# A change to a kernel

A Trainium2 kernel in Tile for eight cores. Each change is traced through the code before it is run; then its result is given, and at the end why.

## The inputs

From the reference program:

~~~python
kernel_name = 'mk_vit_tower_postln_d1_tok_img768_r4_76e0e3'
~~~

The reference program's inputs, by name, type and shape, before any split over the cores:

~~~text
x: bfloat16 [64, 3, 112, 112]
L0_tok_W: bfloat16 [192, 768]
L0_attn_w_attn: bfloat16 [192, 576]
L0_attn_b_attn: bfloat16 [576]
L0_attn_w_proj: bfloat16 [192, 192]
L0_attn_b_proj: bfloat16 [192]
L0_attn_rel_emb: bfloat16 [511, 16]
L0_ffn_Wg: bfloat16 [8, 192]
L0_ffn_bg: bfloat16 [8]
L0_ffn_Wqkv: bfloat16 [576, 192]
L0_ffn_bqkv: bfloat16 [576]
L0_ffn_Wproj: bfloat16 [192, 192]
L0_ffn_bproj: bfloat16 [192]
L0_ffn_A: bfloat16 [8, 16, 192]
L0_ffn_ba: bfloat16 [8, 16]
L0_ffn_Bm: bfloat16 [8, 576, 16]
L0_ffn_bb: bfloat16 [8, 576]
~~~

## The kernel

This version passes the check below.

~~~python
import numpy as np
import ml_dtypes
import concourse.bass as bass
import concourse.tile as tile
from concourse import mybir
from concourse.libnrt import PhysicalAddress, get_dma_mask_from_physical, logical_to_physical_core_id
BF = mybir.dt.bfloat16
F16 = mybir.dt.float16
F32 = mybir.dt.float32
ACTF = mybir.ActivationFunctionType
ALU = mybir.AluOpType
AX = mybir.AxisListType
T = 49
NP = 4
W = 64
NT = 8 * W
BIG = -1.0e30
ORDER = """
WM7 XR00 XR01 XP00 XP01 XE002 XE001 WT0 XE010 XE000 WT1 XR11 XE012 ED02 XE011 XR10 WE1:A XP11 WE0:D XP10 XE111
ED10 EM0 XE101 XE110 XE100 XE112 XE102 EM1 EE0:D EL0 QD000 Q00 EE1:A KW QD010 Q01 EL1 Qk00:A KX Qw00:A QD020
Qd00:D Q02 Qv01:A Qv00:A Qk01:D Qp00:P SA00 Qw02:A Qw01:D PC Qv02:A Qd01:D KY Qk02:D SB00 Qp01:D TM000 PCf:A
Sn00 PA Qp02:P QD030 Q03 PCe:D Sd00 Qd02:P SA01 Qv03:A PAe:D TT00 Qk03:D Qw03:D SB01 E00 Te00 Qp03:D PB Qd03:D
Sn01 Y00 PBe:A TM010 PD Sd01 Yl00 SA02 Yx00 PDe0:A SB02 Yy00 TT01 Sn02 PDe1:A Z00 Sd02 SA03 Te01 Zs00 SB03 E01
Zm00 Sn03 Y01 Zl00 TM020 Zx00 Yl01 TT02 Zh00 Yx01 Sd03 UD00 U0 Te02 E02 Yy01 Uh0:D Z01 Ul0 Y02 UD11 Zs01 Yl02
G0 Zm01 TM031 Yx02 Ga0 Zl01 Gb0 TT03 Zx01 Yy02 Gx0 Zh01 Z02 Gk0 Te03 Gr0 U1 Gw0 E03 Zs02 Uh1:A Gz0 Y03 Ul1 H0
Yl03 Zm02 G1 Hb0:D Yx03 Ha0:D Zl02 Ga1 Yy03 UD22 Zx02 Gb1 Zh02 Gx1 Z03 Gk1 U2 Gr1 Zs03 UD31 Uh2:A Gw1 Zm03 Gz1
Zl03 Ul2 H1 Zx03 Zh03 G2 Hb1:A Ha1:A Ga2 U3 Gb2 QD101 Uh3:A Q10 Gx2 Ul3 Gk2 G3 Gr2 Qk10:A QD111 Gw2 Ga3 Qv10:A
Q11 Gz2 Qd10:P Qw10:A Gb3 Qp10:D Gx3 H2 Gk3 Qk11:A Gr3 SA10 Gw3 Hb2:A Qp11:P Qd11:D Ha2:A TM100 SB10 Qv11:A Gz3
QD120 Q12 Qw11:A Sn10 H3 Qk12:A Sd10 SA11 Hb3:A SB11 Qd12:D Qp12:P Ha3:A TT10 Qw12:A Sn11 Qv12:A QD130 Q13 Te10
Sd11 SA12 Qk13:A TM110 SB12 TT11 Qv13:A Qd13:D Qw13:A Sn12 E11 Te11 E10 Y10 Qp13:D SA13 Sd12 Yl10 TM120 Y11
Yx10 SB13 TT12 Yl11 Yy10 Yx11 Sn13 Z10 Te12 E12 Yy11 Sd13 Y12 TM130 Z11 Zs10 Yl12 TT13 Zm10 Yx12 Zs11 Zl10 Yy12
Zx10 E13 Zm11 Te13 Zh10 O0 Z12 Zl11 Zs12 Y13 Zx11 Zm12 Zh11 O1 Yl13 Zl12 Yx13 Zx12 Yy13 Zh12 O2 Z13 Zs13 Zm13
Zl13 Zx13 Zh13 O3
"""
def input_shard_spec():
    return {"x": (("core_a", "core_b", "hbm"), None, None, None)}
def _consts():
    p = np.arange(128)
    ident = np.eye(128, dtype=np.float32)
    half = p // 64
    tok = p % 64
    ok = tok < T
    obd = ((half[:, None] == half[None, :]) & ok[:, None] & ok[None, :]).astype(np.float32)
    c = np.arange(32)
    obd32 = ((half[:, None] == (c // 16)[None, :]) & ok[:, None]).astype(np.float32)
    j = np.arange(T)
    i2 = ((tok[:, None] == j[None, :])).astype(np.float32)
    mask_s = np.where(j[None, :] > np.minimum(tok, T - 1)[:, None], BIG, 0.0).astype(np.float32)
    mask_t = np.where((tok[:, None] > j[None, :]) & ok[:, None], BIG, 0.0).astype(np.float32)
    slot_img = (p // 16) % 2
    sel = np.stack([(slot_img == 0), (slot_img == 1)], 1).astype(np.float32)
    mv4 = np.stack([((p // 16) % 4 == v) for v in range(4)], 1).astype(np.float32)
    parts = [("ident", ident), ("mv4", mv4), ("i2", i2), ("mask_s", mask_s), ("mask_t", mask_t), ("obd", obd),
             ("obd32", obd32), ("sel", sel)]
    offs, o = {}, 0
    for n, a in parts:
        offs[n] = (o, a.shape[1])
        o += a.shape[1]
    o += o % 2
    blob = np.zeros((128, o), np.float32)
    for n, a in parts:
        blob[:, offs[n][0]:offs[n][0] + a.shape[1]] = a
    return blob.astype(ml_dtypes.bfloat16), offs
def _ap(t, dims, offset=0):
    a = t
    return bass.AP(tensor=a.tensor, offset=a.offset + offset, ap=[list(a.ap[0])] + [list(d) for d in dims])
def kernel(tc: tile.TileContext, ins: dict, outs: list) -> None:
    nc = tc.nc
    out = outs[0]
    PE, ACT, DVE, POOL = nc.tensor, nc.scalar, nc.vector, nc.gpsimd
    blob, offs = _consts()
    cdram = nc.inline_tensor(blob, name="kconst")
    def cp(eng, o, i):
        if eng is ACT:
            ACT.copy(out=o, in_=i)
        else:
            eng.tensor_copy(out=o, in_=i)
    import contextlib
    with contextlib.ExitStack() as es:
        es.enter_context(nc.allow_low_precision("16-bit matmul operands"))
        wp = es.enter_context(tc.tile_pool(name="w", bufs=1))
        sb = es.enter_context(tc.tile_pool(name="sb", bufs=4))
        ps = es.enter_context(tc.tile_pool(name="ps", bufs=1, space=bass.MemoryType.PSUM))
        def bank(name):
            return ps.tile([128, 512], F32, tag="mm", bufs=4, name=name)
        def two(tag, name, dt=F32):
            return ps.tile([128, 2, 512 if dt is F32 else 1024], dt, tag=tag, name=name)
        ACT.preload_act_table_set("natural_log_exp_and_others")
        xs = wp.tile([84, 2, 1792], BF, name="xs")
        xv = ins["x"][:, :, :, :].flatten().rearrange("(h p f) -> p h f", h=2, p=84)
        ws = wp.tile([96, 2, 768], BF, name="ws")
        cs = wp.tile([128, blob.shape[1] - 128], BF, name="cs")
        idt = wp.tile([128, 128], BF, name="idt")
        wa = wp.tile([97, 2, 576], BF, name="wa")
        wa1 = wp.tile([97, 2, 2, 64], BF, name="wa1")
        rel = wp.tile([128, 16, 16], BF, name="rel")
        eb = [wp.tile([97, 192], BF, name=f"eb{a}") for a in range(2)]
        wqx = wp.tile([64, 9, 224], BF, name="wqx")
        las = wp.tile([128, 192], BF, name="las")
        wgs = wp.tile([8, 192], BF, name="wgs")
        bmx = wp.tile([64, 8, 9, 16], BF, name="bmx")
        bmr = wp.tile([64, 9, 96], BF, name="bmr")
        wq2 = wp.tile([128, 2, 576], BF, name="wq2")
        wg2 = wp.tile([97, 2, 136], BF, name="wg2")
        bm2 = wp.tile([104, 576], BF, name="bm2")
        wps = wp.tile([96, 2, 192], BF, name="wps")
        rv = ins["L0_attn_rel_emb"][0:T - 1, :]
        bmv = ins["L0_ffn_Bm"][:, :, :]
        SP = nc.sync
        zz = wp.tile([128, 512], BF, name="zz")
        wpj = [wp.tile([128, 2, 3, 192], BF, name=f"wpj{a}") for a in range(2)]
        DVE.memset(zz[:], 0.0)
        POOL.memset(rel[:], 0.0)
        POOL.memset(wpj[0][:], 0.0)
        SP.dma_start(out=xs[:, 0, :], in_=xv[:, 0, :])
        nc.scalar.dma_start(out=idt[:], in_=cdram[:, 0:128])
        SP.dma_start(out=ws[:], in_=ins["L0_tok_W"][:, :].rearrange("(c p) d -> p c d", p=96))
        nc.scalar.dma_start(out=xs[:, 1, :], in_=xv[:, 1, :])
        SP.dma_start(out=wa[0:96, :, :], in_=ins["L0_attn_w_attn"][:, :].rearrange("(c p) o -> p c o", p=96))
        nc.scalar.dma_start(out=wa[96:97, 0, :], in_=ins["L0_attn_b_attn"][:].unsqueeze(0))
        SP.dma_start(out=cs[:], in_=cdram[:, 128:])
        SP.dma_start(out=rel[1:T, 4:16, :],
                     in_=bass.AP(tensor=rv.tensor, offset=rv.offset, ap=[[16, T - 1], [0, 12], [1, 16]]))
        SP.dma_start(out=eb[0][96:97, :], in_=ins["L0_attn_b_proj"][:].unsqueeze(0))
        SP.dma_start(out=wqx[:, :, 0:192], in_=ins["L0_ffn_Wqkv"][:, :].rearrange("(k p) c -> p k c", p=64))
        SP.dma_start(out=las[:], in_=ins["L0_ffn_A"][:, :, :].rearrange("e r c -> (e r) c"))
        SP.dma_start(out=wgs[:], in_=ins["L0_ffn_Wg"][:, :])
        SP.dma_start(out=bmx[:].rearrange("p e k r -> p (e k) r"),
                     in_=bass.AP(tensor=bmv.tensor, offset=bmv.offset, ap=[[16, 64], [1024, 72], [1, 16]]))
        for v in range(4):
            for ii in range(2):
                r = 32 * v + 16 * ii
                SP.dma_start(out=wpj[0][r:r + 16, ii, :, :],
                             in_=ins["L0_attn_w_proj"][:, :].rearrange("(g p) c -> p g c", p=64)[16 * v:16 * v + 16, :, :])
        SP.dma_start(out=wps[:], in_=ins["L0_ffn_Wproj"][:, :].rearrange("(k p) c -> p k c", p=96))
        SP.dma_start(out=wg2[96:97, 0, 0:8], in_=ins["L0_ffn_bg"][:].unsqueeze(0))
        SP.dma_start(out=wg2[96:97, 0, 8:136], in_=ins["L0_ffn_ba"][:, :].rearrange("e r -> (e r)").unsqueeze(0))
        bq = ins["L0_ffn_bqkv"][:]
        bb = ins["L0_ffn_bb"][:, :]
        for rows, dst, src, n in ((1, wq2[96:97, 0, :], bq, 0), (8, bm2[96:104, :], bb, 576)):
            for c0, o0, step, wd in ((0, 0, 192, 128), (256, 128, 192, 64)):
                SP.dma_start(out=dst[:, c0:c0 + 2 * wd].rearrange("p (a b) -> p a b", a=2),
                             in_=bass.AP(tensor=src.tensor, offset=src.offset + o0,
                                         ap=[[n or 576, rows], [step, 2], [1, wd]]))
            SP.dma_start(out=dst[:, 384:576],
                         in_=bass.AP(tensor=src.tensor, offset=src.offset + 384, ap=[[n or 576, rows], [1, 192]]))
        SP.dma_start(out=eb[1][96:97, :], in_=ins["L0_ffn_bproj"][:].unsqueeze(0))
        def C(n, rows=128):
            o, w = offs[n]
            return cs[0:rows, o - 128:o - 128 + w]
        hT = [wp.tile([128, 2, NT], F16, name=f"hT{a}") for a in range(2)]
        hlo = [wp.tile([96, 2, NT], F16, name=f"hlo{a}") for a in range(2)]
        hwT = wp.tile([104, NT], F16, name="hwT")
        qq = [wp.tile([128, 2, 4, 2 * W], F16, name=f"qq{p}") for p in range(NP)]
        vb = [wp.tile([128, 12, 32], F16, name=f"vb{p}") for p in range(NP)]
        yT = [wp.tile([128, 168], F16, name=f"yT{p}") for p in range(NP)]
        eps = wp.tile([128, 1], F32, name="eps")
        idf = wp.tile([128, 128], F32, name="idf")
        id16 = wp.tile([128, 128], F16, name="id16")
        wT = wp.tile([128, 6, 192], BF, name="wT")
        xT = wp.tile([128, 2, 2, 3, 4 * W], BF, name="xT")
        wpp = wp.tile([96, 24, 2, 16], BF, name="wpp")
        otile = wp.tile([128, NP, 192], BF, name="otile")
        mx = wp.tile([128, 4, 2, T], F16, name="mx")
        i2x = wp.tile([128, T, 12], BF, name="i2x")
        sel32 = wp.tile([128, 2], F32, name="sel32")
        p64 = lambda v: v.rearrange("p (n t) -> p n t", t=W)[:, :, T:W]
        for p in range(NP):
            DVE.memset(vb[p][:], 0.0)
        DVE.memset(hT[0][96:97, 0, :], 1.0)
        POOL.memset(p64(hlo[0][:].rearrange("p c t -> p (c t)")), 0.0)
        POOL.memset(p64(hT[0][0:96, :, :].rearrange("p c t -> p (c t)")), 0.0)
        for p in range(NP):
            POOL.memset(p64(qq[p][:].rearrange("p g v t -> p (g v t)")), 0.0)
            POOL.memset(yT[p][:, 147:168], 0.0)
        POOL.memset(eps[:], 1e-5)
        POOL.tensor_copy(out=wa1[0:96, :, :, :],
                         in_=wa[0:96, :, 0:384].rearrange("p c (a b) -> p c a b", a=2)[:, :, :, 128:192])
        POOL.tensor_copy(out=wa1[96:97, 0, :, :],
                         in_=wa[96:97, 0, 0:384].rearrange("p (a b) -> p a b", a=2)[:, :, 128:192])
        POOL.tensor_copy(out=mx[:], in_=C("mv4").unsqueeze(2).unsqueeze(3).broadcast_to([128, 4, 2, T]))
        POOL.tensor_copy(out=i2x[:], in_=C("i2").unsqueeze(2).broadcast_to([128, T, 12]))
        POOL.tensor_copy(out=sel32[:], in_=C("sel"))
        POOL.tensor_copy(out=idf[:], in_=idt[:])
        POOL.tensor_copy(out=id16[:], in_=idt[:])
        POOL.memset(hT[1][96:97, 0, :], 1.0)
        for t in eb:
            POOL.memset(t[0:96, 96:192], 0.0)
            POOL.tensor_copy(out=t[0:96, 0:96], in_=idt[0:96, 0:96])
        def KW():
            POOL.tensor_copy(out=wqx[:, :, 192:224].rearrange("p k (e r) -> p k e r", e=2),
                             in_=bmx[:, 0:2, :, :].rearrange("p e k r -> p k e r"))
        def KX():
            POOL.tensor_copy(out=bmr[:].rearrange("p k (e r) -> p k e r", e=6),
                             in_=bmx[:, 2:8, :, :].rearrange("p e k r -> p k e r"))
        def KY():
            POOL.tensor_copy(out=wpp[:], in_=wps[:].rearrange("p k c -> p (k c)").rearrange(
                "p (n d) -> p n d", d=16).unsqueeze(2).broadcast_to([96, 24, 2, 16]))
        def toks(v, i0, n):
            return v[:, i0 * W:(i0 + n) * W].rearrange("p (i t) -> p i t", i=n)[:, :, 0:T]
        def sl(p):
            return slice(2 * p * W, (2 * p + 2) * W)
        def mm(o, lhsT, rhs, start=False, stop=False):
            PE.matmul(o, lhsT=lhsT, rhs=rhs, start=start, stop=stop, skip_group_check=True)
        def mk(n, dt=F32):
            return ps.tile([128, 512 if dt is F32 else 1024], dt, tag="mm", bufs=4, name=n)
        live = {}
        def WM(n):
            w_ps = mk("warm")
            for i in range(n):
                mm(w_ps[:], zz[:, 0:128], zz[:], True, True)
        def DU():
            WM(1)
        def XR(h, q):
            xr = live["xr", h, q] = sb.tile([84, 7, 8, 16], BF, name="xr")
            cp((DVE, ACT)[q], xr[:], xs[:, h, q * 896:q * 896 + 896].rearrange("p (y w z) -> p w y z", y=8, w=7))
        def XP(h, q):
            xr = live["xr", h, q]
            x_ps = live["x", h, q] = two(("S", "ST")[q], "xps", BF)[:, 0, :] if h else mk("xps", BF)[:]
            for w in range(7):
                PE.transpose(x_ps[:, w * 84:w * 84 + 84], xr[:, w, :, :].rearrange("p y z -> p (y z)"), idt[0:84, 0:84])
        def XE(h, q, c):
            src = _ap(live["x", h, q], [[21, 4], [1, 7], [84, 7]], offset=c * 7)
            dst = xT[:, h, q, c, :].rearrange("p (b t) -> p b t", t=W)[:, :, 0:T].rearrange("p b (y x) -> p b y x", y=7)
            cp((ACT, DVE)[q], dst, src)
        def WT(u):
            wt_ps = live["w", u] = mk("wtps", BF)[:, 0:576].rearrange("p (k c) -> p k c", k=3)
            for k in range(3):
                for c in range(2):
                    kk = u * 3 + k
                    PE.transpose(wt_ps[:, k, c * 96:(c + 1) * 96], ws[:, c, kk * 128:(kk + 1) * 128], idt[0:96, 0:96])
        def WE(u, eng):
            cp(eng, wT[:, u * 3:u * 3 + 3, :], live["w", u])
        def fill(t, n):
            for i in range(n):
                mm(t[:], zz[:, 0:128], zz[:], True, True)
        def ED(h, n):
            fill(live.setdefault(("h", h), mk("hps")), n)
        def EM(h):
            h_ps = live["h", h]
            for m in range(2):
                n = 0
                for c in range(3):
                    for q in range(2):
                        mm(h_ps[0:96, m * 196:m * 196 + 196], wT[:, c * 2 + q, m * 96:(m + 1) * 96],
                           toks(xT[:, h, q, c, :], 0, 4), n == 0 and m == 0, n == 5)
                        n += 1
        def hview(t, h):
            return t[0:96, :, 4 * h * W:4 * (h + 1) * W].rearrange("p c (i t) -> p c i t", t=W)[:, :, :, 0:T]
        def EE(h, eng):
            cp(eng, hview(hT[0], h), live["h", h][0:96, 0:392].rearrange("p (c i t) -> p c i t", c=2, t=T))
        def EL(h):
            DVE.tensor_tensor(out=hview(hlo[0], h), in0=live["h", h][0:96, 0:392].rearrange("p (c i t) -> p c i t", c=2, t=T),
                              in1=hview(hT[0], h), op=ALU.subtract)
        qdst = {0: 0, 1: 64, 3: 128, 4: 192, 2: 256, 5: 320, 6: 384, 7: 448, 8: 512}
        def PA():
            t_ps = live["pa"] = mk("wqps", BF)
            for k in range(9):
                PE.transpose(t_ps[0:96, qdst[k]:qdst[k] + 64], wqx[:, k, 0:96], idt[0:64, 0:64])
        def PAe(eng):
            cp(eng, wq2[0:96, 0, :], live["pa"][0:96, 0:576])
        def PB():
            t_ps = live["pb"] = mk("wqps", BF)
            for k in range(9):
                PE.transpose(t_ps[:, qdst[k]:qdst[k] + 64], wqx[:, k, 96:224], idt[0:64, 0:64])
        def PBe(eng):
            cp(eng, wq2[:, 1, :], live["pb"][:, 0:576])
        def PC():
            t_ps = live["pc"] = mk("bmps", BF)
            for k in range(9):
                PE.transpose(t_ps[0:96, qdst[k]:qdst[k] + 64], bmr[:, k, :], idt[0:64, 0:64])
            g = t_ps[0:96, 576:848].rearrange("p (c o) -> p c o", c=2)
            for c in range(2):
                PE.transpose(g[:, c, 8:136], las[:, c * 96:(c + 1) * 96], idt[:])
            for c in range(2):
                PE.transpose(g[:, c, 0:8], wgs[:, c * 96:(c + 1) * 96], idt[0:8, 0:8])
        def PCe(eng):
            cp(eng, wg2[0:96, :, :], live["pc"][0:96, 576:848].rearrange("p (c o) -> p c o", c=2))
        def PCf(eng):
            cp(eng, bm2[0:96, :], live["pc"][0:96, 0:576])
        def PD():
            t_ps = live["pd"] = mk("wpps", BF)
            for g in range(3):
                for k in range(2):
                    PE.transpose(t_ps[:, g * 192 + k * 96:g * 192 + (k + 1) * 96],
                                 wpp[:, k * 12 + g * 4:k * 12 + g * 4 + 4, :, :].rearrange("p n i d -> p (n i d)"),
                                 idt[0:96, 0:96])
        def PDe(ii, eng):
            src = live["pd"][:, 0:576].rearrange("p (g c) -> p g c", g=3)
            if eng is ACT:
                ACT.activation(out=wpj[1][:, ii, :, :], in_=src, func=ACTF.Copy, scale=sel32[:, ii:ii + 1])
            else:
                DVE.tensor_scalar(out=wpj[1][:, ii, :, :], in0=src, scalar1=sel32[:, ii:ii + 1], scalar2=None,
                                  op0=ALU.mult)
        qks, pts, h2s, tgs, dds, yzs = {}, {}, {}, {}, {}, {}
        def Q(a, p):
            h = hT[a]
            m_ps = live["q", p]
            t0 = toks(h[0:97, 0, :], 2 * p, 2)
            t1 = toks(h[0:(128 if a else 96), 1, :], 2 * p, 2)
            for u in range(3):
                o = m_ps[:, u * 2 * T:(u + 1) * 2 * T]
                if a:
                    mm(o, wq2[0:97, 0, u * 128:u * 128 + 128], t0, u == 0)
                    mm(o, wq2[:, 1, u * 128:u * 128 + 128], t1)
                    mm(o, bm2[:, u * 128:u * 128 + 128], toks(hwT[:], 2 * p, 2), False, True)
                else:
                    w0 = wa1[0:97, 0, :, :].rearrange("p a b -> p (a b)") if u == 2 else wa[0:97, 0, u * 192:u * 192 + 128]
                    w1 = wa1[0:96, 1, :, :].rearrange("p a b -> p (a b)") if u == 2 else wa[0:96, 1, u * 192:u * 192 + 128]
                    mm(o, w0, t0, u == 0)
                    mm(o, w1, t1, False, u == 0)
                    if u:
                        mm(o, rel[:].rearrange("p s d -> p (s d)")[:, (64 if u == 1 else 0):(192 if u == 1 else 128)],
                           idt[:, 0:T].unsqueeze(1).broadcast_to([128, 2, T]), False, True)
            v_ps = m_ps[:, 6 * T:6 * T + 192]
            if a:
                mm(v_ps, h[0:97, 0, sl(p)], wq2[0:97, 0, 384:576])
                mm(v_ps, h[:, 1, sl(p)], wq2[:, 1, 384:576])
                mm(v_ps, hwT[:, sl(p)], bm2[:, 384:576], False, True)
            else:
                mm(v_ps, h[0:97, 0, sl(p)], wa[0:97, 0, 384:576])
                mm(v_ps, h[0:96, 1, sl(p)], wa[0:96, 1, 384:576], False, True)
        def QD(a, p, n):
            live["q", p] = mk("qkv")
            fill(live["q", p], n)
        def Qk(a, p, eng):
            qk = qks[a, p] = sb.tile([128, 3, 2, T], F16, name="qk")
            cp(eng, qk[:], live["q", p][:, 0:6 * T].rearrange("p (u i t) -> p u i t", u=3, t=T))
        def Qm(eng, a, p, g, r):
            o = qq[p][128 - r:128, g, :, :].rearrange("p v (i t) -> p v i t", t=W)[:, :, :, 0:T]
            eng.tensor_tensor(out=o, in0=qks[a, p][0:r, 2 * g, :, :].unsqueeze(1).broadcast_to([r, 4, 2, T]),
                              in1=mx[0:r, :, :, :], op=ALU.mult)
        def Qd(a, p, eng):
            Qm(eng, a, p, 0, 128)
        def Qp(a, p, eng):
            Qm(eng, a, p, 1, 64)
        def Qv(a, p, eng):
            cp(eng, vb[p][0:T, :, 0:16], live["q", p][0:T, 6 * T:6 * T + 192].rearrange("p (h d) -> p h d", d=16))
        def Qw(a, p, eng):
            cp(eng, vb[p][64:64 + T, :, 16:32],
               live["q", p][64:64 + T, 6 * T:6 * T + 192].rearrange("p (h d) -> p h d", d=16))
        groups = ((64, 0, 0, 1), (64, 1, 1, 2), (0, 0, 2, 0))
        def blk(t, pos):
            b, c = pos // 2, (pos % 2) * 256
            return t[:, b, c:c + 196]
        def all3(t):
            return _ap(t[:, 0, :], [[256, 3], [1, 196]])
        def causal(t, name):
            for r0, pos in ((64, 0), (0, 2), (64, 1)):
                for ii in range(2):
                    r = slice(r0, r0 + 64)
                    mm(blk(t, pos)[64 * ii:64 * ii + 64, :], idt[r, r],
                       C(name)[r, :].unsqueeze(1).broadcast_to([64, 4, T]), pos != 1)
        def kof(a, p, r0, g, ii):
            return qks[a, p][r0:r0 + 64, 1 + g, ii, :]
        def SA(a, p):
            s_ps = live["s"] = two("S", "s_ps")
            if a == 0:
                causal(s_ps, "mask_s")
            heads(a, p, (groups[0], groups[2]))
        def SB(a, p):
            heads(a, p, (groups[1],))
        def heads(a, p, gs):
            s_ps = live["s"]
            for v in range(4):
                for r0, g, pos, grp in gs:
                    for ii in range(2):
                        mm(blk(s_ps, pos)[64 * ii:64 * ii + 64, v * T:v * T + T],
                           qq[p][r0:r0 + 64, g, v, ii * W:ii * W + W], kof(a, p, r0, g, ii),
                           a == 1 and v == 0 and pos != 1, True)
        def Sn(a, p):
            nm = live["nm", p] = sb.tile([128, 12], BF, name="nm")
            DVE.tensor_reduce(out=nm[:].rearrange("p (g v) -> p g v", g=3),
                              in_=all3(live["s"]).rearrange("p g (v j) -> p g v j", v=4),
                              axis=AX.X, op=ALU.max, negate=True)
        def Sd(a, p):
            nm = live["nm", p]
            dd = dds[a, p] = sb.tile([128, T, 12], BF, name="dd")
            DVE.tensor_tensor(out=dd[:], in0=i2x[:], in1=nm[:].unsqueeze(1).broadcast_to([128, T, 12]), op=ALU.mult)
        def TM(a, p, nd):
            t_ps = live["t"] = two("ST", "t_ps")
            for i in range(nd):
                mm(t_ps[:, 1, 256:512], zz[:, 0:128], zz[:, 0:256], True, True)
            if a == 0:
                causal(t_ps, "mask_t")
        def TT(a, p):
            t_ps = live["t"]
            for pos in (0, 1, 2):
                mm(blk(t_ps, pos), C("obd"), dds[a, p][:, :, pos * 4:pos * 4 + 4].rearrange("p i h -> p h i"),
                   a == 1 and pos != 1)
            for gs in ((groups[0], groups[2]), (groups[1],)):
                for r0, g, pos, grp in gs:
                    for ii in range(2):
                        mm(blk(t_ps, pos)[64 * ii:64 * ii + T, :], kof(a, p, r0, g, ii),
                           qq[p][r0:r0 + 64, g, :, ii * W:ii * W + T], False, True)
        def Te(a, p):
            t_ps = live["t"]
            pt = pts[a, p] = sb.tile([128, 3, 4, T], F16, name="pt")
            ACT.activation(out=pt[:].rearrange("p g v i -> p g (v i)"), in_=all3(t_ps), func=ACTF.Exp, scale=0.25)
        def E(a, p):
            yz = yzs[a, p] = mk("yz")
            z_ps = yz[:, 294:486]
            mm(z_ps, hT[a][0:97, 0, sl(p)], eb[a][:], True)
            mm(z_ps[:, 96:192], hT[a][0:96, 1, sl(p)], idt[0:96, 0:96])
            if a == 0:
                for c in range(2):
                    mm(z_ps[:, c * 96:c * 96 + 96], hlo[0][:, c, sl(p)], idt[0:96, 0:96])
        def Y(a, p):
            pt, y_ps = pts[a, p], yzs[a, p][:, 0:294]
            for r0, g, pos, grp in groups:
                for v in range(4):
                    mm(y_ps[32 * v:32 * v + 32, pos * T:pos * T + T], vb[p][:, 4 * grp + v, :], pt[:, pos, v, :],
                       False, True)
            for v in range(4):
                mm(y_ps[32 * v:32 * v + 32, 147:294], C("obd32"), pt[:, :, v, :], False, True)
        def Yl(a, p):
            rs = live["rs", p] = sb.tile([128, 147], F32, name="rs")
            ACT.activation(out=rs[:], in_=yzs[a, p][:, 147:294], func=ACTF.Ln)
        def Yx(a, p):
            rs = live["rs", p]
            ACT.activation(out=rs[:], in_=rs[:], func=ACTF.Exp, scale=-1.0)
        def Yy(a, p):
            DVE.tensor_tensor(out=yT[p][:, 0:147], in0=yzs[a, p][:, 0:147], in1=live["rs", p][:], op=ALU.mult)
        def Z(a, p):
            z_ps = yzs[a, p][:, 294:486]
            for r0, g, pos, grp in groups:
                for ii in range(2):
                    mm(z_ps[64 * ii:64 * ii + 64, :], yT[p][:, pos * T:pos * T + 64], wpj[a][:, ii, grp, :],
                       False, pos == 2)
        def Zs(a, p):
            st6 = live["st6", p] = sb.tile([128, 6], F32, name="st6")
            DVE.bn_stats(out=st6[:], in_=yzs[a, p][:, 294:486])
        def Zm(a, p):
            mv = live["mv", p] = sb.tile([128, 2], F32, name="mv")
            DVE.bn_aggr(out=mv[:], in_=live["st6", p][:])
        def Zl(a, p):
            rstd = live["rstd", p] = sb.tile([128, 1], F32, name="rstd")
            ACT.activation(out=rstd[:], in_=live["mv", p][:, 1:2], func=ACTF.Ln, bias=eps[:], scale=1.0)
        def Zx(a, p):
            rstd = live["rstd", p]
            ACT.activation(out=rstd[:], in_=rstd[:], func=ACTF.Exp, scale=-0.5)
        def Zh(a, p):
            z_ps, mv, rstd = yzs[a, p][:, 294:486], live["mv", p], live["rstd", p]
            if a == 0:
                h2 = h2s[p] = sb.tile([128, 192], F32, name="h2")
                ho = h2[:]
            else:
                ho = otile[:, p, :]
            DVE.tensor_scalar(out=ho, in0=z_ps, scalar1=mv[:, 0:1], scalar2=rstd[:], op0=ALU.subtract, op1=ALU.mult)
        def UD(p, n):
            tgs[p] = mk("tg")
            fill(tgs[p], n)
        def U(p):
            tg = tgs[p]
            x_ps = tg[0:96, 0:256].rearrange("p (c t) -> p c t", c=2)
            for c in range(2):
                PE.transpose(x_ps[:, c, :], h2s[p][:, c * 96:(c + 1) * 96], idf[:])
        def Uh(p, eng):
            cp(eng, hT[1][0:96, :, sl(p)], tgs[p][0:96, 0:256].rearrange("p (c t) -> p c t", c=2))
        def Ul(p):
            DVE.tensor_tensor(out=hlo[1][:, :, sl(p)], in0=tgs[p][0:96, 0:256].rearrange("p (c t) -> p c t", c=2),
                              in1=hT[1][0:96, :, sl(p)], op=ALU.subtract)
        def G(p):
            h = hT[1]
            g_ps = tgs[p][:, 256:392]
            mm(g_ps, h[0:97, 0, sl(p)], wg2[0:97, 0, :], True)
            mm(g_ps, h[0:96, 1, sl(p)], wg2[0:96, 1, :])
            for c in range(2):
                mm(g_ps[:, 0:8], hlo[1][:, c, sl(p)], wg2[0:96, c, 0:8], False, c == 1)
        def Ga(p):
            m8 = live["m8", p] = sb.tile([128, 8], F32, name="m8")
            DVE.max(out=m8[:], in_=tgs[p][:, 256:264])
        def Gb(p):
            lm = live["lm", p] = sb.tile([128, 8], F32, name="lm")
            DVE.tensor_scalar(out=lm[:], in0=tgs[p][:, 256:264], scalar1=live["m8", p][:, 0:1], scalar2=None,
                              op0=ALU.subtract)
        def Gx(p):
            ex = live["ex", p] = sb.tile([128, 8], F32, name="ex")
            sm = live["sm", p] = sb.tile([128, 1], F32, name="sm")
            ACT.activation(out=ex[:], in_=live["lm", p][:], func=ACTF.Exp, accum_out=sm[:])
        def Gr(p):
            ri = live["ri", p] = sb.tile([128, 1], F32, name="ri")
            DVE.reciprocal(out=ri[:], in_=live["sm", p][:])
        def Gk(p):
            mk_ = live["mk", p] = sb.tile([128, 8], F32, name="mk")
            DVE.scalar_tensor_tensor(out=mk_[:], in0=tgs[p][:, 256:264], scalar=live["m8", p][:, 1:2],
                                     in1=live["ex", p][:], op0=ALU.is_ge, op1=ALU.mult)
        def Gw(p):
            hw = dds["hw", p] = sb.tile([128, 136], F16, name="hw")
            DVE.tensor_scalar(out=hw[:, 128:136], in0=live["mk", p][:], scalar1=live["ri", p][:], scalar2=2.0,
                              op0=ALU.mult, op1=ALU.mult)
        def Gz(p):
            hw = dds["hw", p]
            DVE.tensor_tensor(out=hw[:, 0:128].rearrange("p (e r) -> p e r", r=16),
                              in0=tgs[p][:, 264:392].rearrange("p (e r) -> p e r", r=16),
                              in1=hw[:, 128:136].unsqueeze(2).broadcast_to([128, 8, 16]), op=ALU.mult)
        def H(p):
            hw = dds["hw", p]
            x16 = tgs[p][:, 0:256].bitcast(F16)
            PE.transpose(x16[96:128, 0:128], hw[:, 0:32], id16[:])
            PE.transpose(x16[0:104, 128:256], hw[:, 32:136], id16[:])
        def Ha(p, eng):
            cp(eng, hT[1][96:128, 1, sl(p)], tgs[p][:, 0:256].bitcast(F16)[96:128, 0:128])
        def Hb(p, eng):
            cp(eng, hwT[:, sl(p)], tgs[p][:, 0:256].bitcast(F16)[0:104, 128:256])
        gath = nc.dram_tensor("gath", (NP, 8, 2, T * 192), BF)
        cc = es.enter_context(tc.collective(replica_groups=[list(range(8))], shared_outs=[gath[:, :, :, :]], sems=NP))
        def O(p):
            for arm in tc.SwitchCoreId([mybir.EngineType.Pool], n=256):
                rank = arm.logical % 8
                root = logical_to_physical_core_id(arm.logical - rank, arm.node_id_4, trn_type="TRN2")
                pa = PhysicalAddress.from_phys(root, node_id=arm.node_id_4)
                if rank:
                    for ii in range(2):
                        cc.remote_dma(gath[p, rank, ii, :].rearrange("(t e) -> t e", t=T),
                                      otile[64 * ii:64 * ii + T, p, :], remote_sem=cc.sems[p], pid=pa.pnc,
                                      routing_id=pa.rid, dma_engine_mask=get_dma_mask_from_physical(arm.pa.phys, root))
                else:
                    if p == 0:
                        cc.wait_entry_barrier(synchronizes=[gath[:, :, :, :]])
                    mates = [logical_to_physical_core_id(arm.logical + r, arm.node_id_4, trn_type="TRN2")
                             for r in range(1, 8)]
                    n = 2 * sum(bin(get_dma_mask_from_physical(m, root)).count("1") for m in mates)
                    cc.wait_inc(cc.sems[p], n, acquire=[gath[p, :, :, :]])
                    g = gath[p, :, :, :]
                    o = out[:, :, :]
                    m, rn = T * 24, 2 * T * 192
                    nc.gpsimd.dma_start(
                        out=bass.AP(tensor=o.tensor, offset=o.offset + (NP + p) * rn,
                                    ap=[[m, 16], [NP * rn, 7], [1, m]]),
                        in_=bass.AP(tensor=g.tensor, offset=g.offset + rn, ap=[[m, 16], [rn, 7], [1, m]]))
            for ii in range(2):
                SP.dma_start(out=out[2 * p + ii, :, :], in_=otile[64 * ii:64 * ii + T, p, :])
        fns = dict(locals())
        with tc.manual_schedule(engines={mybir.EngineType.PE, mybir.EngineType.Activation, mybir.EngineType.DVE,
                                         mybir.EngineType.Pool}):
            for step in ORDER.split():
                name, _, eng = step.partition(":")
                fn = name.rstrip("0123456789")
                fns[fn](*(int(c) for c in name[len(fn):]), **({"eng": {"A": ACT, "D": DVE, "P": POOL}[eng]} if eng else {}))
~~~

## The check

Each version is built for the chip and then run in the instruction-level simulator with its race detector on. The run must end, and the outputs must be finite and agree with the reference within bounds. A version can fail by a data race, a semaphore race, a deadlock, NaN or inf, wrong values, a read of memory that it has not written, or a refusal by the build. The simulator fills memory that was never written with NaN and refuses most reads of bytes that still belong to an earlier tile. Tile gives a tile its slot at its first write; tiles of one tag take their slots in the order in which the code first writes them, while other ready work may be reordered; a deadlock over slots is found when the kernel is built.

## Change 1, to the kernel above

~~~diff
--- before.py
+++ after.py
@@ -20,17 +20,16 @@
 ED10 EM0 XE101 XE110 XE100 XE112 XE102 EM1 EE0:D EL0 QD000 Q00 EE1:A KW QD010 Q01 EL1 Qk00:A KX Qw00:A QD020
 Qd00:D Q02 Qv01:A Qv00:A Qk01:D Qp00:P SA00 Qw02:A Qw01:D PC Qv02:A Qd01:D KY Qk02:D SB00 Qp01:D TM000 PCf:A
 Sn00 PA Qp02:P QD030 Q03 PCe:D Sd00 Qd02:P SA01 Qv03:A PAe:D TT00 Qk03:D Qw03:D SB01 E00 Te00 Qp03:D PB Qd03:D
-Sn01 Y00 PBe:A TM010 PD Sd01 Yl00 SA02 Yx00 PDe0:A SB02 Yy00 TT01 Sn02 PDe1:A Z00 Sd02 SA03 Te01 Zs00 SB03 E01
-Zm00 Sn03 Y01 Zl00 TM020 Zx00 Yl01 TT02 Zh00 Yx01 Sd03 UD00 U0 Te02 E02 Yy01 Uh0:D Z01 Ul0 Y02 UD11 Zs01 Yl02
-G0 Zm01 TM031 Yx02 Ga0 Zl01 Gb0 TT03 Zx01 Yy02 Gx0 Zh01 Z02 Gk0 Te03 Gr0 U1 Gw0 E03 Zs02 Uh1:A Gz0 Y03 Ul1 H0
-Yl03 Zm02 G1 Hb0:D Yx03 Ha0:D Zl02 Ga1 Yy03 UD22 Zx02 Gb1 Zh02 Gx1 Z03 Gk1 U2 Gr1 Zs03 UD31 Uh2:A Gw1 Zm03 Gz1
-Zl03 Ul2 H1 Zx03 Zh03 G2 Hb1:A Ha1:A Ga2 U3 Gb2 QD101 Uh3:A Q10 Gx2 Ul3 Gk2 G3 Gr2 Qk10:A QD111 Gw2 Ga3 Qv10:A
-Q11 Gz2 Qd10:P Qw10:A Gb3 Qp10:D Gx3 H2 Gk3 Qk11:A Gr3 SA10 Gw3 Hb2:A Qp11:P Qd11:D Ha2:A TM100 SB10 Qv11:A Gz3
-QD120 Q12 Qw11:A Sn10 H3 Qk12:A Sd10 SA11 Hb3:A SB11 Qd12:D Qp12:P Ha3:A TT10 Qw12:A Sn11 Qv12:A QD130 Q13 Te10
-Sd11 SA12 Qk13:A TM110 SB12 TT11 Qv13:A Qd13:D Qw13:A Sn12 E11 Te11 E10 Y10 Qp13:D SA13 Sd12 Yl10 TM120 Y11
-Yx10 SB13 TT12 Yl11 Yy10 Yx11 Sn13 Z10 Te12 E12 Yy11 Sd13 Y12 TM130 Z11 Zs10 Yl12 TT13 Zm10 Yx12 Zs11 Zl10 Yy12
-Zx10 E13 Zm11 Te13 Zh10 O0 Z12 Zl11 Zs12 Y13 Zx11 Zm12 Zh11 O1 Yl13 Zl12 Yx13 Zx12 Yy13 Zh12 O2 Z13 Zs13 Zm13
-Zl13 Zx13 Zh13 O3
+Sn01 Y00 PBe:A TM010 PD Sd01 SA02 Yr00 PDe0:A SB02 Yy00 TT01 Sn02 PDe1:A Z00 Sd02 SA03 Te01 Zs00 SB03 E01 Zm00
+Sn03 Y01 TM020 Zx00 TT02 Zh00 Yr01 Sd03 UD00 U0 Te02 E02 Yy01 Uh0:D Z01 Ul0 Y02 UD11 Zs01 G0 Zm01 TM031 Yr02
+Ga0 Gb0 TT03 Zx01 Yy02 Gx0 Zh01 Z02 Gk0 Te03 Gr0 U1 Gw0 E03 Zs02 Uh1:A Gz0 Y03 Ul1 H0 Zm02 G1 Hb0:D Yr03 Ha0:D
+Ga1 Yy03 UD22 Zx02 Gb1 Zh02 Gx1 Z03 Gk1 U2 Gr1 Zs03 UD31 Uh2:A Gw1 Zm03 Gz1 Ul2 H1 Zx03 Zh03 G2 Hb1:A Ha1:A Ga2
+U3 Gb2 QD101 Uh3:A Q10 Gx2 Ul3 Gk2 G3 Gr2 Qk10:A QD111 Gw2 Ga3 Qv10:A Q11 Gz2 Qd10:P Qw10:A Gb3 Qp10:D Gx3 H2
+Gk3 Qk11:A Gr3 SA10 Gw3 Hb2:A Qp11:P Qd11:D Ha2:A TM100 SB10 Qv11:A Gz3 QD120 Q12 Qw11:A Sn10 H3 Qk12:A Sd10
+SA11 Hb3:A SB11 Qd12:D Qp12:P Ha3:A TT10 Qw12:A Sn11 Qv12:A QD130 Q13 Te10 Sd11 SA12 Qk13:A TM110 SB12 TT11
+Qv13:A Qd13:D Qw13:A Sn12 E11 Te11 E10 Y10 Qp13:D SA13 Sd12 TM120 Y11 Yr10 SB13 TT12 Yy10 Yr11 Sn13 Z10 Te12
+E12 Yy11 Sd13 Y12 TM130 Z11 Zs10 TT13 Zm10 Yr12 Zs11 Yy12 Zx10 E13 Zm11 Te13 Zh10 O0 Z12 Zs12 Y13 Zx11 Zm12
+Zh11 O1 Yr13 Zx12 Yy13 Zh12 O2 Z13 Zs13 Zm13 Zx13 Zh13 O3
 """
 def input_shard_spec():
     return {"x": (("core_a", "core_b", "hbm"), None, None, None)}
@@ -152,6 +151,7 @@
         hlo = [wp.tile([96, 2, NT], F16, name=f"hlo{a}") for a in range(2)]
         hwT = wp.tile([104, NT], F16, name="hwT")
         qq = [wp.tile([128, 2, 4, 2 * W], F16, name=f"qq{p}") for p in range(NP)]
+        qk = [wp.tile([128, 3, 2, W], F16, name=f"qk{p}") for p in range(NP)]
         vb = [wp.tile([128, 12, 32], F16, name=f"vb{p}") for p in range(NP)]
         yT = [wp.tile([128, 168], F16, name=f"yT{p}") for p in range(NP)]
         eps = wp.tile([128, 1], F32, name="eps")
@@ -172,6 +172,7 @@
         POOL.memset(p64(hT[0][0:96, :, :].rearrange("p c t -> p (c t)")), 0.0)
         for p in range(NP):
             POOL.memset(p64(qq[p][:].rearrange("p g v t -> p (g v t)")), 0.0)
+            POOL.memset(qk[p][:, :, :, T:W], 0.0)
             POOL.memset(yT[p][:, 147:168], 0.0)
         POOL.memset(eps[:], 1e-5)
         POOL.tensor_copy(out=wa1[0:96, :, :, :],
@@ -292,7 +293,7 @@
             else:
                 DVE.tensor_scalar(out=wpj[1][:, ii, :, :], in0=src, scalar1=sel32[:, ii:ii + 1], scalar2=None,
                                   op0=ALU.mult)
-        qks, pts, h2s, tgs, dds, yzs = {}, {}, {}, {}, {}, {}
+        pts, h2s, tgs, dds, yzs = {}, {}, {}, {}, {}
         def Q(a, p):
             h = hT[a]
             m_ps = live["q", p]
@@ -324,11 +325,10 @@
             live["q", p] = mk("qkv")
             fill(live["q", p], n)
         def Qk(a, p, eng):
-            qk = qks[a, p] = sb.tile([128, 3, 2, T], F16, name="qk")
-            cp(eng, qk[:], live["q", p][:, 0:6 * T].rearrange("p (u i t) -> p u i t", u=3, t=T))
+            cp(eng, qk[p][:, :, :, 0:T], live["q", p][:, 0:6 * T].rearrange("p (u i t) -> p u i t", u=3, t=T))
         def Qm(eng, a, p, g, r):
             o = qq[p][128 - r:128, g, :, :].rearrange("p v (i t) -> p v i t", t=W)[:, :, :, 0:T]
-            eng.tensor_tensor(out=o, in0=qks[a, p][0:r, 2 * g, :, :].unsqueeze(1).broadcast_to([r, 4, 2, T]),
+            eng.tensor_tensor(out=o, in0=qk[p][0:r, 2 * g, :, 0:T].unsqueeze(1).broadcast_to([r, 4, 2, T]),
                               in1=mx[0:r, :, :, :], op=ALU.mult)
         def Qd(a, p, eng):
             Qm(eng, a, p, 0, 128)
@@ -351,8 +351,8 @@
                     r = slice(r0, r0 + 64)
                     mm(blk(t, pos)[64 * ii:64 * ii + 64, :], idt[r, r],
                        C(name)[r, :].unsqueeze(1).broadcast_to([64, 4, T]), pos != 1)
-        def kof(a, p, r0, g, ii):
-            return qks[a, p][r0:r0 + 64, 1 + g, ii, :]
+        def kof(p, r0, g, ii, n):
+            return qk[p][r0:r0 + 64, 1 + g, ii, 0:n]
         def SA(a, p):
             s_ps = live["s"] = two("S", "s_ps")
             if a == 0:
@@ -366,7 +366,7 @@
                 for r0, g, pos, grp in gs:
                     for ii in range(2):
                         mm(blk(s_ps, pos)[64 * ii:64 * ii + 64, v * T:v * T + T],
-                           qq[p][r0:r0 + 64, g, v, ii * W:ii * W + W], kof(a, p, r0, g, ii),
+                           qq[p][r0:r0 + 64, g, v, ii * W:ii * W + W], kof(p, r0, g, ii, T),
                            a == 1 and v == 0 and pos != 1, True)
         def Sn(a, p):
             nm = live["nm", p] = sb.tile([128, 12], BF, name="nm")
@@ -383,16 +383,15 @@
                 mm(t_ps[:, 1, 256:512], zz[:, 0:128], zz[:, 0:256], True, True)
             if a == 0:
                 causal(t_ps, "mask_t")
+            for gs in ((groups[0], groups[2]), (groups[1],)):
+                for r0, g, pos, grp in gs:
+                    for ii in range(2):
+                        mm(blk(t_ps, pos)[64 * ii:64 * ii + W, :], kof(p, r0, g, ii, W),
+                           qq[p][r0:r0 + 64, g, :, ii * W:ii * W + T], a == 1 and pos != 1)
         def TT(a, p):
             t_ps = live["t"]
             for pos in (0, 1, 2):
-                mm(blk(t_ps, pos), C("obd"), dds[a, p][:, :, pos * 4:pos * 4 + 4].rearrange("p i h -> p h i"),
-                   a == 1 and pos != 1)
-            for gs in ((groups[0], groups[2]), (groups[1],)):
-                for r0, g, pos, grp in gs:
-                    for ii in range(2):
-                        mm(blk(t_ps, pos)[64 * ii:64 * ii + T, :], kof(a, p, r0, g, ii),
-                           qq[p][r0:r0 + 64, g, :, ii * W:ii * W + T], False, True)
+                mm(blk(t_ps, pos), C("obd"), dds[a, p][:, :, pos * 4:pos * 4 + 4].rearrange("p i h -> p h i"), False, True)
         def Te(a, p):
             t_ps = live["t"]
             pt = pts[a, p] = sb.tile([128, 3, 4, T], F16, name="pt")
@@ -413,12 +412,9 @@
                        False, True)
             for v in range(4):
                 mm(y_ps[32 * v:32 * v + 32, 147:294], C("obd32"), pt[:, :, v, :], False, True)
-        def Yl(a, p):
+        def Yr(a, p):
             rs = live["rs", p] = sb.tile([128, 147], F32, name="rs")
-            ACT.activation(out=rs[:], in_=yzs[a, p][:, 147:294], func=ACTF.Ln)
-        def Yx(a, p):
-            rs = live["rs", p]
-            ACT.activation(out=rs[:], in_=rs[:], func=ACTF.Exp, scale=-1.0)
+            DVE.reciprocal(out=rs[:], in_=yzs[a, p][:, 147:294])
         def Yy(a, p):
             DVE.tensor_tensor(out=yT[p][:, 0:147], in0=yzs[a, p][:, 0:147], in1=live["rs", p][:], op=ALU.mult)
         def Z(a, p):
@@ -433,11 +429,10 @@
         def Zm(a, p):
             mv = live["mv", p] = sb.tile([128, 2], F32, name="mv")
             DVE.bn_aggr(out=mv[:], in_=live["st6", p][:])
-        def Zl(a, p):
+        def Zx(a, p):
             rstd = live["rstd", p] = sb.tile([128, 1], F32, name="rstd")
-            ACT.activation(out=rstd[:], in_=live["mv", p][:, 1:2], func=ACTF.Ln, bias=eps[:], scale=1.0)
-        def Zx(a, p):
-            rstd = live["rstd", p]
+            var = live["mv", p][:, 1:2]
+            ACT.activation(out=rstd[:], in_=var, func=ACTF.Ln, bias=eps[:], scale=1.0)
             ACT.activation(out=rstd[:], in_=rstd[:], func=ACTF.Exp, scale=-0.5)
         def Zh(a, p):
             z_ps, mv, rstd = yzs[a, p][:, 294:486], live["mv", p], live["rstd", p]
~~~

### Trace

1. The hunks in order.
- ORDER: `Yl`, `Yx` and `Zl` go. `Yr` stands where `Yx` stood, and every other step keeps its relative place.
- New `wp` tiles `qk[p]`, [128,3,2,64] F16, one per pair.
- New POOL memset of `qk[p][:, :, :, T:W]`.
- The dict `qks` is dropped.
- `Qk` writes `qk[p][:, :, :, 0:T]`, and `Qm` reads it.
- `kof(p, r0, g, ii, n)` replaces the old `kof`; `heads` passes n=T.
- `TM` gains the six key-by-query matmuls, now 64 output rows wide, on tag "ST". `TT` keeps only the `obd` matmuls, with start False.
- `Yr` is one DVE reciprocal out of PSUM. `Zx` holds both the Ln and the Exp and first writes `rstd`.

2. Names. `fn = name.rstrip("0123456789")` turns Yr00 into `Yr`, which is in `locals()`, and the arguments 0,0 fit `Yr(a, p)`. TM031 gives a=0, p=3, nd=1, as before. No printed line still uses `qks`. No nested function assigns `qk` any more, so closures see the list. All names resolve.

3. Does `kof(..., W)` read unwritten bytes? Columns 0:49 of each (u, i) come from `Qk`, and columns 49:64 from `POOL.memset(qk[p][:, :, :, T:W], 0.0)` on all 128 partitions. The memset stands before the scheduled block and the matmuls later read those bytes, so Tile records the read after write. Layer 1 rewrites only 0:49, so the pad stays zero. All 64 columns are defined in both layers.

4. Is each `qk[p]`/`qq[p]` written before the moved matmuls? For p=0, layer 0: Qk00, Qd00 and Qp00 precede SA00, and TM000 comes after SB00. Middle trip: Qk02, Qd02 and Qp02 precede TM020. For p=3: Qk03, Qd03 and Qp03 are long before TM031. In layer 1, Qk10, Qd10 and Qp10 precede TM100; Qk11, Qd11 and Qp11 precede TM110; Qk12, Qd12 and Qp12 precede TM120; Qk13, Qd13 and Qp13 precede TM130. No TM can pick up the earlier layer's values.

5. Single storage per pair across layers: can Qk10 overwrite `qk[0]` while layer 0 reads it? The layer 0 readers are Qd00, Qp00, SA00, SB00 and TM000, all earlier in the code, so Tile orders the write after them. Those readers do not depend on Qk10, so no cycle forms.

6. Accumulation bits in layer 0, TM000 with nd=0. `causal` writes pos 0 (bank 0) with start, pos 2 (bank 1) with start, then pos 1 (bank 0, column 256) without. Each is done for ii=0 and ii=1, covering partitions 0-63 and 64-127. The new matmuls use `a == 1 and pos != 1`, False here, so they add. `TT` adds `obd` over 128 rows. The three terms are those of the earlier order, only permuted; a masked entry stays at about -1e30 and its Exp is 0.

7. Bits in layer 1, TM100, no causal. The loop order is pos 0, pos 2, pos 1. Pos 0, ii=0 starts and clears bank 0 on quadrants 0 and 1; ii=1 does so on quadrants 2 and 3. Pos 2 does the same in bank 1. Pos 1 comes last without start and finds its columns' bits clear in bank 0, so it overwrites. The Trainium skill's PSUM page states this rule: `first_mm` clears the bank's bits on the written quadrants, and a later matmul overwrites where they are clear. Had pos 1 come before pos 0 it would have been lost; the tuple `((groups[0], groups[2]), (groups[1],))` puts it after.

8. Rows 49 to 63 and 113 to 127 in layer 1: formerly `obd` overwrote them first. Now the 64-wide stationary operand writes zeros there, since `qk` pad columns are zero and `qq` columns 0:49 are finite. `obd` then adds zero, its pad columns being 0. `Te` reads all 128 partitions and gets exp(0)=1, and the zero rows of `vb` and `obd32` remove it. This is where a T-wide `kof` would have met stale data; W is passed.

9. Do writes from two row tiles meet in one bank? The PSUM page warns that Tile gives only queue order there. Pos 0 and 1 both use r0=64 and lie in bank 0; pos 2 uses r0=0 and lies in bank 1. `causal` pairs rows and positions identically. So the two 64-row tiles never share a bank. The `obd` and warm-up fills use all 128 rows, overlapping both tiles rather than running beside them. ii only changes the column tile.

10. Slots of tag "ST", one buffer. In layer 1 the first write moves from TT1p to TM1p, so PE waits earlier for the previous tile's last reader. TM100 follows Te03, TM110 follows Te10, TM120 follows Te11, TM130 follows Te12. Each of those needs only earlier work: Te10 needs TT10, which stands before it. `live["t"]` is also consumed by its own TT and Te before the next TM. No slot cycle appears.

11. Slots of "mm", "rs" and "rstd". The E, QD and UD steps keep their relative order, and `yz` is still released by Zh after Zx. `rs` is written at Yr and last read at Yy, with four slots. `rstd` is now written at Zx, after Zm of the same pair, and read by Zh. The removed ACT steps carried no explicit waits.

12. `Yr`: DVE may read fp32 PSUM and write an fp32 SBUF tile, and there is one tensor input. Columns 147:294 come from the `obd32` matmuls in Y on all 128 partitions, sums of exponentials over the 49 real tokens, which the former Ln also needed positive. Each Yr follows its Y. The DVE page warns that same-engine read after write needs a semaphore; Yr to Yy is a tile dependency that Tile covers. PE writes to that bank are in the same tile, hence serialised.

13. `Zx`: Ln from `mv` to `rstd`, then Exp in place, a Tile-tracked dependency on ACT. Both functions are in the preloaded set. The arithmetic is unchanged.

14. `Qm` operands: both inputs start at partition 0, with the shape [r,4,2,49] after broadcast. SBUF: four tiles of 768 bytes replace four slots of 588 bytes before padding; growth is small.

15. Weighing: the riskiest new access is the start-flag handover in layer 1's TM, closed by the pos order 0, 2, 1 and by the zero memset of the pad. No traced place leaves a fault, so the forecast is that the version passes, with some doubt over unprinted builder checks.

Verdict before the run: it passes the check (chance of passing: 88 in 100).

### Result

The version passed the check.

## Why change 1 passed

A near version read memory that it had not written, or went out of bounds:

~~~text
concourse.bass_interp.WorkerFailure: Worker process crashed during simulation: 1 (exit code 1), 2 (exit code 1), 3 (exit code 1), 4 (exit code 1), 5 (exit code 1), 6 (exit code 1), 7 (exit code 1), 8 (exit code 1)
Worker 1 raised RuntimeError: Attempt to read data for psum tensor t_ps_976 (id: 37) accessed memory that's potentially conflicting with
- t_ps_744 (line 86, id: 30)
(The other workers' errors are in this exception's `raised`, and on stderr.)
~~~

From that version to this one (the hunks that bear on the fault; 2 others are left out):

~~~diff
--- before.py
+++ after.py
@@ -152,4 +152,5 @@
         hwT = wp.tile([104, NT], F16, name="hwT")
         qq = [wp.tile([128, 2, 4, 2 * W], F16, name=f"qq{p}") for p in range(NP)]
+        qk = [wp.tile([128, 3, 2, W], F16, name=f"qk{p}") for p in range(NP)]
         vb = [wp.tile([128, 12, 32], F16, name=f"vb{p}") for p in range(NP)]
         yT = [wp.tile([128, 168], F16, name=f"yT{p}") for p in range(NP)]
@@ -172,4 +173,5 @@
         for p in range(NP):
             POOL.memset(p64(qq[p][:].rearrange("p g v t -> p (g v t)")), 0.0)
+            POOL.memset(qk[p][:, :, :, T:W], 0.0)
             POOL.memset(yT[p][:, 147:168], 0.0)
         POOL.memset(eps[:], 1e-5)
@@ -324,9 +326,8 @@
             fill(live["q", p], n)
         def Qk(a, p, eng):
-            qk = qks[a, p] = sb.tile([128, 3, 2, T], F16, name="qk")
-            cp(eng, qk[:], live["q", p][:, 0:6 * T].rearrange("p (u i t) -> p u i t", u=3, t=T))
+            cp(eng, qk[p][:, :, :, 0:T], live["q", p][:, 0:6 * T].rearrange("p (u i t) -> p u i t", u=3, t=T))
         def Qm(eng, a, p, g, r):
             o = qq[p][128 - r:128, g, :, :].rearrange("p v (i t) -> p v i t", t=W)[:, :, :, 0:T]
-            eng.tensor_tensor(out=o, in0=qks[a, p][0:r, 2 * g, :, :].unsqueeze(1).broadcast_to([r, 4, 2, T]),
+            eng.tensor_tensor(out=o, in0=qk[p][0:r, 2 * g, :, 0:T].unsqueeze(1).broadcast_to([r, 4, 2, T]),
                               in1=mx[0:r, :, :, :], op=ALU.mult)
         def Qd(a, p, eng):
@@ -351,6 +352,6 @@
                     mm(blk(t, pos)[64 * ii:64 * ii + 64, :], idt[r, r],
                        C(name)[r, :].unsqueeze(1).broadcast_to([64, 4, T]), pos != 1)
-        def kof(a, p, r0, g, ii):
-            return qks[a, p][r0:r0 + 64, 1 + g, ii, :]
+        def kof(p, r0, g, ii, n):
+            return qk[p][r0:r0 + 64, 1 + g, ii, 0:n]
         def SA(a, p):
             s_ps = live["s"] = two("S", "s_ps")
@@ -386,5 +387,5 @@
                 for r0, g, pos, grp in gs:
                     for ii in range(2):
-                        mm(blk(t_ps, pos)[64 * ii:64 * ii + T, :], kof(a, p, r0, g, ii),
+                        mm(blk(t_ps, pos)[64 * ii:64 * ii + W, :], kof(p, r0, g, ii, W),
                            qq[p][r0:r0 + 64, g, :, ii * W:ii * W + T], a == 1 and pos != 1)
         def TT(a, p):
~~~

The easiest place to break is layer 1. There `TM` has no `causal`, so the key-by-query matmuls are the tile's first writes, and `TT` now adds `obd` over all 128 rows with start False. What keeps it right is `mm(blk(t_ps, pos)[64 * ii:64 * ii + W, :], kof(p, r0, g, ii, W),`. It writes 64 rows per half, and rows 49-63 and 113-127 become zeros from `POOL.memset(qk[p][:, :, :, T:W], 0.0)`.

The near version wrote only `64 * ii:64 * ii + T`, 49 rows. Its start cleared the written bits of those quadrants. By the PSUM skill page, any matmul write then sets the bits of its columns on all 32 partitions of a written quadrant, inactive ones included. The `obd` matmul therefore accumulated in rows 49-63 and 113-127 onto what the slot's earlier tile left. The message names `t_ps_976` against `t_ps_744`, two tiles of the single-buffer tag "ST"; it does not name the reading instruction, likely that `obd` matmul in layer 1. In layer 0, `causal` writes all 64 rows per half. In layer 1 the original kernel put `obd` first, over 128 rows, with start at positions 0 and 2. The near version's effect on a chip is not run.

The trace in hindsight. The forecast was right. Step 8 decided it: it asked what the pad rows hold once `obd` no longer comes first, and named the near version's fault, "This is where a T-wide `kof` would have met stale data". Steps 3 and 7 supply its two supports, the memset of the pad columns and the order of positions 0, 2, 1. No step's conclusion is proved false. Step 9 misplaces a source: the PSUM page says nothing of Tile's queue order, only that different row tiles may not access one bank at the same time and that software must keep them apart. Recounted: 768 and 588 bytes in step 14, the four `TM1p` steps after `Te03`, `Te10`, `Te11` and `Te12` in step 10, and the bank split in step 9 all hold. Step 15's doubt over "unprinted builder checks" rested on no printed line; the pass settles it for the build, along with the slot order of "ST".

To carry over. When a narrower matmul becomes a PSUM tile's first write and a wider one then accumulates over it, check that the first writes cover every row of the later one. The PSUM skill page's per-quadrant written bits make uncovered rows add onto old data.
